# A change to a kernel

A Trainium2 kernel in raw Bass. Each change is traced through the code before it is run; then its result is given, and at the end why.

## The inputs

From the reference program:

~~~python
kernel_name = 'mk_gnn_preln_d1_gnn_r32_729cb2'
~~~

The reference program's inputs, by name, type and shape:

~~~text
x: float32 [3125, 160]
src: int32 [50000]
dst: int32 [50000]
edge_attr_4: float32 [50000, 4]
node_vec1: float32 [3125, 1]
L0_gnn_wm000: float32 [64, 1, 64]
L0_gnn_wm011: float32 [64, 1, 32]
L0_gnn_wm101: float32 [32, 1, 32]
L0_gnn_wm110: float32 [32, 1, 64]
L0_gnn_lm0: float32 [64, 64]
L0_gnn_lm1: float32 [32, 32]
L0_gnn_wu000: float32 [64, 64, 64]
L0_gnn_wu011: float32 [64, 32, 32]
L0_gnn_wu101: float32 [32, 64, 32]
L0_gnn_wu110: float32 [32, 32, 64]
L0_gnn_lu0: float32 [64, 64]
L0_gnn_lu1: float32 [32, 32]
~~~

## The kernel

This version passes the check below. Parts that the changes do not touch are left out, as marked.

~~~python
from contextlib import ExitStack
import numpy as np
import concourse.bass as bass
from concourse import mybir
def gnn_layer(nc, x, src, dst, edge_attr, wm000, wm011, wm101, wm110, lm0, lm1,
              wu000, wu011, wu101, wu110, lu0, lu1, out):
    f32, i32 = mybir.dt.float32, mybir.dt.int32
    ALU, ACT, AX = mybir.AluOpType, mybir.ActivationFunctionType, mybir.AxisListType
    N, D = x.shape
    E = src.shape[0]
    M0, M1 = lm0.shape[0], lm1.shape[0]
    V = 3 * M1
    P = 128
    NB = 25
    B = N // NB
    assert B * NB == N and B <= P and M0 + V == D
    NS = -(-NB // 2)
    REC = 6
    PP, T, W, SPLIT = 121, 16, 8, 2
# ... lines 20 to 30 left out
    NLP = NL + NL % 2
    HALF_L = NLP // 2
# ... lines 33 to 35 left out
    GT = 2
# ... lines 37 to 43 left out
    NSLOT = 8
    NPART = 2
    AHEAD = 2
    ZB, ZS, ZH, TW = D, 2 * D, 2 * D + M1, 2 * D + M1 + V
    ZW = TW + V
    GW = D + M1
# ... lines 50 to 52 left out
    FAN1 = 2 * M0 * M1
    C3 = 1.0 / np.sqrt(3.0)
    C0 = M0 * M0 // P
    C1 = M1 * M1 // P
    NC = C0 + C1
    TQ = 4
# ... lines 59 to 70 stand in the diff
    ctx = ExitStack()
    with ctx:
        def sb(name, shape, dt=f32):
            return ctx.enter_context(nc.sbuf_tensor(name, shape, dt))
        def sem(name):
            return ctx.enter_context(nc.semaphore(name))
        hx_sb = sb("hx_sb", [B, NB, D])
        ident = sb("ident", [P, P])
        gblk_i = sb("gblk_i", [P, NJ * P], i32)
        s = {n: sem(n) for n in (
# ... lines 81 to 86 left out
        h0T_stored = [sem(f"h0T_stored{i}") for i in range(2)]
        early = ExitStack()
        def eb(name, shape, dt=f32):
            return early.enter_context(nc.sbuf_tensor(name, shape, dt))
# ... lines 91 to 99 left out
        WSIZE, RSIZE = T * P, T * NCOMBO * REC
        NWIN = 3
# ... lines 102 to 105 left out
        def recs_of(i):
            lo = NWIN * WSIZE + (2 if i % 2 else i // 2 % 2) * RSIZE
# ... lines 108 to 152 left out
        h1T = eb("h1T", [V, 2, B])
# ... lines 154 to 157 left out
        cps = early.enter_context(nc.psum_tensor("count_prefix", [P, 2, 512], f32))
# ... lines 159 to 167 left out
        psS = early.enter_context(nc.psum_tensor("list_sums", [P, 2, 512], f32))
# ... lines 169 to 176 left out
        with early, nc.Block() as block:
            @block.sync
            def _(sp):
# ... lines 180 to 209 left out
                for k in range(3):
                    rows = slice(k * M1, (k + 1) * M1)
# ... lines 212 to 217 left out
                sp.dma_start(rec_dram[0:DUMP, :].rearrange("t c -> (t c)").rearrange(
                    "(p r f) -> p r f", p=P, f=ZCOL),
                    zeros[:, None, :].broadcast_to([P, pieces, ZCOL])).then_inc(s["zero_sent"], 16)
# ... lines 221 to 227 left out
                hv = h_dram.rearrange("(b p) f -> p b f", p=B)
                tv = table.rearrange("(b p) f -> p b f", p=B)
                for b in range(NB):
# ... lines 231 to 236 stand in the diff
                    if b == 12:
                        sp.wait_ge(s["h_ready"], 2 * NB)
                        for r0, r1 in SPLITS:
                            sp.dma_start(hv[r0:r1, :, :], h_sb[r0:r1, :, :]).then_inc(s["h_stored"], 16)
                            sp.dma_start(tv[r0:r1, :, ZH:TW], h_sb[r0:r1, :, M0:D]).then_inc(s["h_stored"], 16)
                sp.wait_ge(s["h_stored"], 64)
# ... lines 243 to 249 stand in the diff
                pool.memset(src_i[r0:PP, TAIL:EC], NS * 2 * B).then_inc(s["pads_set"], 1)
                pool.memset(dst_i[r0:PP, TAIL:EC], 0).then_inc(s["pads_set"], 1)
                pool.memset(ea[r0:PP, TAIL:EC, :], 0.0).then_inc(s["pads_set"], 1)
# ... lines 253 to 255 left out
                def row(tile, pattern, base, step):
# ... lines 257 to 295 left out
                for i in range(NL + LAG):
                    if i % 2 == 1 and i < NL:
# ... lines 298 to 301 left out
                        cs = slice(i * T, (i + 1) * T)
# ... lines 303 to 325 left out
            def _(act):
# ... lines 327 to 334 left out
                for part, c in ((U0[:, 0:M0], 1 / np.sqrt(M0)), (U0[:, M0:2 * M0 + M1], 1 / np.sqrt(FAN_M)),
                                (U0[:, 2 * M0 + M1:], 1 / np.sqrt(M0)), (U1[:, 0:V], 1 / np.sqrt(M1)),
                                (U1[:, V:2 * V], 1 / np.sqrt(FAN_M)), (U1[:, 2 * V:], 1 / np.sqrt(M1))):
                    act.activation(part, part, ACT.Copy, scale=float(c)).then_inc(s["U_scaled"], 1)
# ... lines 339 to 342 left out
                act.wait_ge(s["means_ready"], NB)
                act.activation(nrm[:, 0, :], sums_x[:, 0, :], ACT.Copy, scale=-1.0 / D).then_inc(s["means_ready"], 1)
                act.wait_ge(s["means_ready"], NB + 1)
# ... lines 346 to 348 left out
                act.wait_ge(s["squares_ready"], NB)
                act.wait_ge(s["consts_made"], 18)
                act.activation(nrm[:, 1, :], sums_x[:, 1, :], ACT.Sqrt, bias=eps[:, 0:1], scale=1.0 / D
                               ).then_inc(s["std_ready"], 1)
                def copy_turned(b):
                    slot = b % 2
# ... lines 355 to 361 stand in the diff
                    slot = b % 2
                    act.wait_ge(s["tab_ready"], b + 1)
                    if b >= TABS:
                        act.wait_ge(tab_stored[b % TABS], 32 * (b // TABS))
                        act.wait_ge(s["x_added"], 2 * (b - TABS) + 2)
                    act.activation(tab[:, b % TABS, :], psTab[0:B, slot, :], ACT.Copy).then_inc(s["tab_copied"], 1)
# ... lines 368 to 399 left out
            def _(pe):
                pe.wait_ge(s["consts_made"], 17)
                pe.wait_ge(s["counts_ready"], 1)
                for i in range(2):
                    part = cnt[:, i * HALF_L:(i + 1) * HALF_L, :].rearrange("p l b -> p (l b)")
                    cols = slice(i * 256, i * 256 + HALF_L * NS)
                    pe.matmul(cps[:, 1, cols], ones[0:PP, :], part, start=True, stop=True)
                    last = pe.matmul(cps[0:PP, 0, cols], lower[0:PP, 0:PP], part, start=True, stop=True)
                last.then_inc(s["prefix_ready"], 1)
                def sum_list(i):
# ... lines 410 to 416 left out
                    for t in range(T):
                        last = pe.matmul(psS[0:n, i % 2, 0:P], recs[:, t * n:(t + 1) * n], wins[:, t * P:(t + 1) * P],
# ... lines 419 to 457 left out
            def _(dve):
# ... lines 459 to 519 left out
                def place_windows():
# ... lines 521 to 540 left out
                    step = ea[:, :, :].rearrange("p t c -> p (t c)")[:, 0:NLP * (NS + 1)].rearrange(
# ... lines 542 to 554 left out
                def build_list(i):
                    cs = slice(i * T, (i + 1) * T)
# ... lines 557 to 561 left out
                    last = dve.tensor_tensor(wins, iw_ps[0:PP, None, :].broadcast_to([PP, T, P]),
# ... lines 563 to 583 left out
                def norms():
                    dve.wait_ge(s["std_ready"], 1)
                    link(dve.reciprocal(nrm[:, 2, :], nrm[:, 1, :]))
                    dve.tensor_tensor(nrm[:, 3, :], nrm[:, 0, :], nrm[:, 2, :], ALU.mult).then_inc(s["norm_ready"], 1)
# ... lines 588 to 597 left out
                            rank_lists(BOUNDS[c], BOUNDS[c + 1])
        def lb(name, shape, dt=f32):
            return ctx.enter_context(nc.sbuf_tensor(name, shape, dt))
# ... lines 601 to 617 stand in the diff
        O = sums.enter_context(nc.sbuf_tensor("O", [P, NSLOT, GT, 2 * B], f32))
        rv = sums.enter_context(nc.sbuf_tensor("rv", [P, 2, GT, 3, M1], f32))
        nodes = sums.enter_context(nc.sbuf_tensor("node_numbers", [P, 2 * B], f32))
        one = sums.enter_context(nc.sbuf_tensor("one", [P, 1], f32))
        gp = sums.enter_context(nc.psum_tensor("G_part", [P, NPART, 512], f32))
        q = {n: sem(n) for n in (
            "numbers_made", "G_zeroed", "G_added", "one_hots", "products", "distances", "G_part_ready",
            "rv_step", "indices_made", "weights_loaded", "weights_scaled")}
        gathered = [sem(f"gathered{i}") for i in range(NSLOT)]
        assert NSLOT % NPART == 0
        LOADS = (0, 4, 16, 40, 80, 130, 180, NG)
        recs_loaded = [sem(f"recs_loaded{i}") for i in range(len(LOADS) - 1)]
        slots_of = rec_dram[0:DUMP, :].rearrange("r (j f) -> (r j) f", f=REC).rearrange(
            "(g p j) f -> p g (j f)", p=P, j=GT)
        n_weights = []
        def load_of(g):
            return [c for c in range(len(LOADS) - 1) if LOADS[c] <= g < LOADS[c + 1]][0]
        with sums, nc.Block() as block:
            @block.sync
            def _(sp):
# ... lines 638 to 641 left out
                wl = q["weights_loaded"]
                sp.dma_start(W110[:, :], wm110[:, 0, :]).then_inc(wl, 16)
                for i in range(2):
                    sp.dma_start(W0[i * M0:(i + 1) * M0, 0:HC, :],
                                 wu000[i * HC:(i + 1) * HC].rearrange("u v w -> v u w")).then_inc(wl, 16)
# ... lines 647 to 666 stand in the diff
                pool.iota(nodes[:, :], pattern=[[1, 2 * B]], base=1, channel_multiplier=0,
                          allow_small_or_imprecise_dtypes=True).then_inc(q["numbers_made"], 1)
                pool.memset(one[:, :], 1.0).then_inc(q["numbers_made"], 1)
                for g in range(NG):
                    slot, turn = g % NSLOT, g // NSLOT
# ... lines 672 to 674 left out
                    for j in range(GT):
                        t = g * GT + j
                        pool.indirect_dma_start(
                            Z[:, slot, j, 0:TW], None, table,
                            bass.IndirectOffsetOnAxis(ap=idx[:, t:t + 1], axis=0)).then_inc(gathered[slot], 16)
            @block.scalar
            def _(act):
                def make_indices(c):
                    act.wait_ge(recs_loaded[c], 16)
                    ts = slice(LOADS[c] * GT, LOADS[c + 1] * GT)
                    act.activation(idx[:, ts], rec_all[:, ts, 1], ACT.Copy).then_inc(q["indices_made"], 1)
                def scaled(dst, of, c):
                    act.activation(dst, of, ACT.Copy, scale=float(c)).then_inc(q["weights_scaled"], 1)
# ... lines 688 to 690 left out
                for g in range(NG):
                    slot, turn = g % NSLOT, g // NSLOT
# ... lines 693 to 704 left out
                    if g == 100:
                        act.wait_ge(q["weights_loaded"], 16 * n_weights[0])
                        scaled(W110[:, :], W110[:, :], C3 / np.sqrt(FAN_M))
                    if g == 110:
                        scaled(W0[:, 0:C0, :], W0[:, 0:C0, :], 1 / np.sqrt(FAN0))
# ... lines 710 to 718 stand in the diff
                    slot, turn = g % NSLOT, g // NSLOT
                    pe.wait_ge(q["one_hots"], g + 1)
                    pe.wait_ge(q["products"], (GT + 2) * (g + 1))
                    if g >= NPART:
                        pe.wait_ge(q["G_added"], g - NPART + 1)
                    for i in range(2):
                        to = gp[0:B, slot % NPART, i * GW:(i + 1) * GW]
                        for j in range(GT):
                            of = O[:, slot, j, i * B:(i + 1) * B]
                            pe.matmul(to, of, Z[:, slot, j, 0:GW], start=j == 0, stop=False)
                            last = pe.matmul(to[:, M0:D], of, Z[:, slot, j, TW:ZW], start=False, stop=j == GT - 1)
                    last.then_inc(q["G_part_ready"], 1)
            @block.vector
            def _(dve):
                dve.memset(G[:, :, :], 0.0).then_inc(q["G_zeroed"], 1)
                dve.wait_ge(q["G_zeroed"], 1)
                def products(g):
                    slot, turn, h = g % NSLOT, g // NSLOT, g % 2
                    zs = Z[:, slot, :, :]
                    vecs = rec_all[:, g * GT:(g + 1) * GT, 2:5].unsqueeze(3).broadcast_to([P, GT, 3, M1])
                    dve.wait_ge(recs_loaded[load_of(g)], 16)
                    dve.wait_ge(gathered[slot], 16 * GT * (turn + 1))
                    dve.tensor_tensor(rv[:, h, :, :, :], zs[:, :, ZH:TW].rearrange("p j (k u) -> p j k u", k=3),
                                      vecs, ALU.mult).then_inc(q["rv_step"], 1)
                    dve.tensor_tensor(zs[:, :, TW:ZW].rearrange("p j (k u) -> p j k u", k=3),
                                      zs[:, :, None, ZS:ZH].broadcast_to([P, GT, 3, M1]), vecs, ALU.mult
                                      ).then_inc(q["products"], 1)
                    for j in range(GT):
                        dve.scalar_tensor_tensor(Z[:, slot, j, 0:D], Z[:, slot, j, ZB:ZS], rec_all[:, g * GT + j, 5:6],
                                                 Z[:, slot, j, 0:D], ALU.mult, ALU.add).then_inc(q["products"], 1)
                    dve.wait_ge(q["rv_step"], g + 1)
                    dve.wait_ge(q["products"], (GT + 2) * g + GT + 1)
                    dve.tensor_reduce(zs[:, :, D:GW], rv[:, h, :, :, :].rearrange("p j k u -> p j u k"), AX.X, ALU.add
                                      ).then_inc(q["products"], 1)
                def add(g, at):
# ... lines 754 to 756 left out
                    part = g % NSLOT % NPART
                    dve.tensor_tensor(G[0:B, bass.ds(at, 1), :], G[0:B, bass.ds(at, 1), :],
                                      gp[0:B, part:part + 1, 0:2 * GW], ALU.add).then_inc(q["G_added"], 1)
                for g in range(AHEAD):
                    products(g)
                for g0 in range(0, NG, NSLOT):
                    m = min(NSLOT, NG - g0)
                    at = nc.values_load_multi_w_load_instructions(
                        gblk_i[0:1, g0:g0 + m], engines=[mybir.EngineType.DVE], min_val=0, max_val=NS - 1,
                        skip_runtime_bounds_check_because="VectorE made it as a count, clamped to NS - 1")[1]
                    for i in range(m):
                        if g0 + i + AHEAD < NG:
                            products(g0 + i + AHEAD)
                        add(g0 + i, at[i])
        up = ExitStack()
        def ub(name, shape):
            return up.enter_context(nc.sbuf_tensor(name, shape, f32))
        Gs = ub("Gs", [B, 2, GW])
        G_nodes = G[:, :, :].rearrange("p s (i f) -> p (s i) f", i=2)
        vT = ub("vT", [M1, 2, B])
        a_sb = ub("agg", [B, 2, D])
        a00 = ub("a00", [B, 2, 2, M0])
# ... lines 779 to 789 stand in the diff
        psO = up.enter_context(nc.psum_tensor("psO", [P, 2, 512], f32))
# ... lines 791 to 804 stand in the diff
            with eng.Fori(0, loops) as i:
                for slot in range(2):
                    step(i * 2 + slot, slot, i * 2 + slot + 1)
            for b in range(2 * loops, NB):
                step(b, b % 2, b + 1 if b + 1 < NB else None)
        def from_second(eng, step):
            step(0, 0)
            loops = (NB - 2) // 2
            with eng.Fori(0, loops) as i:
# ... lines 814 to 819 stand in the diff
        def pairs_free(b):
            return 1 if isinstance(b, int) and b == 0 else b * NQ - NQ + 2
        def vectors(a, slot):
            return a[:, slot, M0:D].rearrange("p (k u) -> p k u", k=3)
        with up, nc.Block() as block:
            @block.scalar
            def _(act):
                act.sem_inc(u["chunks_copied"], 2)
                act.sem_inc(u["prepared"], 1)
                act.sem_inc(u["rows_paired"], VF)
                def stage(b, slot):
                    act.activation(Gs[:, slot, :], G_nodes[0:B, bass.ds(b, 1), :].rearrange("p b f -> p (b f)"),
                                   ACT.Copy).then_inc(u["block_staged"], 1)
                def prepare(b, slot, part):
                    act.wait_ge(u["preparing"], 3 * b + 1 + part)
                    def copy(dst, of):
# ... lines 836 to 841 stand in the diff
                    else:
                        copy(a0T[:, slot, :], psA[:, 1, 0:B])
                def pair(b, slot, r):
                    row = 2 * HC + r
# ... lines 846 to 852 stand in the diff
                def step(b, slot, nxt):
                    for c in range(NQ):
                        act.wait_ge(u["chunks_transposed"], b * NQ + c + 1)
                        act.wait_ge(u["chunks_summed"], b * NQ + c + 1)
                        act.activation(PT[:, c % 2, :, :], psP[:, c % 2, 0:TQ * B].rearrange("p (c n) -> p c n", c=TQ),
                                       ACT.Copy).then_inc(u["chunks_copied"], 1)
                        if c == AGG_AT and nxt is not None:
                            prepare(nxt, 1 - slot, 1)
                        if c == A0T_AT and nxt is not None:
                            prepare(nxt, 1 - slot, 2)
                        if c == GT_AT - 1 and has(b + 2):
                            stage(b + 2, slot)
                        if c == GT_AT and has(b + 2):
                            prepare(b + 2, slot, 0)
                        if nxt is not None:
                            all_pairs(nxt, 1 - slot, range(VA * c // NQ, VA * (c + 1) // NQ))
                    act.wait_ge(u["chunks_summed"], b * NQ + NQ + 2)
                    act.activation(sumT[:, slot, :], psO[:, slot, 0:B], ACT.Copy).then_inc(u["sums_copied"], 1)
                for i in range(2):
                    half = slice(i * M0, (i + 1) * M0)
                    act.activation(fold[half, :], ident[half, half], ACT.Copy).then_inc(u["fold_made"], 1)
# ... lines 874 to 879 left out
                pipelined(act, step)
            @block.tensor
            def _(pe):
                pe.sem_inc(u["chunks_summed"], 2)
                idn = ident[0:B, 0:B]
                def prepare(b, slot, part):
# ... lines 886 to 916 stand in the diff
                    pe.matmul(psO[0:B, slot, P:P + M0], sumT[:, slot, :], fold[:, :], start=True, stop=True
                              ).then_inc(u["out0_ready"], 1)
                def step(b, slot):
# ... lines 920 to 943 stand in the diff
                                                    pairs[:, slot, ch * P:(ch + 1) * P], idn)
                            last.then_inc(u["chunks_transposed"], 1)
                        if c == AGG_AT and nxt is not None:
                            prepare(nxt, 1 - slot, 1)
                        if c == A0T_AT and nxt is not None:
                            prepare(nxt, 1 - slot, 2)
# ... lines 950 to 961 stand in the diff
                            pe.wait_ge(u["chunks_copied"], b * NQ + c + 2)
                            for m in range(TQ):
                                last = sum_chunk(PT[:, (c - 1) % 2, m, :], HC + (c - 1) * TQ + m)
# ... lines 965 to 971 stand in the diff
                from_second(pe, step)
# ... lines 973 to 1004 stand in the diff
                                       ).then_inc(u["vectors_ready"], 1)
                def step(b, slot):
# ... lines 1007 to 1052 stand in the diff
                    dve.wait_ge(u["res_stored"], b + 1)
                    dve.tensor_tensor(res[:, slot, None, 0:M0], psO[0:B, slot, None, P:P + M0], hx_sb[:, at, 0:M0], ALU.add
# ... lines 1055 to 1075 stand in the diff
                sp.sem_inc(u["res_stored"], 2)
                def load_hb(b):
                    for i in range(2):
# ... lines 1079 to 1091 stand in the diff
                    sp.wait_ge(u["vectors_ready"], b + 1)
                    for r0, r1 in SPLITS:
                        sp.dma_start(out_v[r0:r1, bass.ds(b, 1), :], res[r0:r1, slot, None, :]).then_inc(stored[slot], 16)
                    sp.wait_ge(stored[slot], (b - slot) * 16 + 32)
# ... lines 1096 to 1119 stand in the diff
_INS = ["x", "src", "dst", "edge_attr_4"] + ["L0_gnn_" + n for n in (
    "wm000", "wm011", "wm101", "wm110", "lm0", "lm1", "wu000", "wu011", "wu101", "wu110", "lu0", "lu1")]
def kernel(**inputs):
    import concourse.bacc as _bacc
# ... lines 1124 to 1126 left out
    for name in _INS:
        a = np.ascontiguousarray(inputs[name])
        arrays[f"in_{name}"] = a
        args.append(nc.dram_tensor(f"in_{name}", a.shape, mybir.dt.from_np(a.dtype), kind="ExternalInput").ap())
    shape = arrays["in_x"].shape
    args.append(nc.dram_tensor("out", shape, mybir.dt.float32, kind="ExternalOutput").ap())
# ... lines 1133 to 1135 left out
~~~

## The check

Each version is built for the chip and then run in the instruction-level simulator with its race detector on. The run must end, and the outputs must be finite and agree with the reference within bounds. A version can fail by a data race, a semaphore race, a deadlock, NaN or inf, wrong values, a read of memory that it has not written, or a refusal by the build. The simulator fills memory that was never written with NaN and refuses most reads of bytes that still belong to an earlier tile. The race detector takes semaphore waits and drains, with what follows from them, as order. Queue order serves between TensorE's matmuls and transposes, except in the row-tile case below; on another engine it does not order a compute instruction's write after an earlier compute instruction's read, whatever the distance. It also counts as data races, when nothing orders them, two engines on one PSUM bank and 32-partition quadrant, reads included; two matmuls from different row tiles of one tiling mode into one bank and quadrant; and two Pool instructions in which different Q7 cores both read or both write the same 16 partitions, the cores being counted from each operand's start partition. A wait on an engine's compute instruction covers its earlier compute instructions. Most reads of SBUF or PSUM bytes last written under another tensor's name are refused, padding included.

## Change 1, to the kernel above

~~~diff
--- before.py
+++ after.py
@@ -59,12 +59,17 @@
     HC = 16
     VA = M0 - 2 * HC
     VF = 16
-    NTC = NC - HC
+    NTC = C0 - HC
+    UL = P // M1
+    QC = 3 * C1
+    NSUM = HC + QC + NTC
+    HM = M1 // 2
     NQ = NTC // TQ
     assert 2 * M0 == P and NQ * TQ == NTC and VA % (2 * TQ) == 0 and VF % (2 * TQ) == 0
     table = nc.dram_tensor("table", (N, TW), f32, kind="Internal").ap()
     h_dram = nc.dram_tensor("h_dram", (N, D), f32, kind="Internal").ap()
     h0t_dram = nc.dram_tensor("h0t_dram", (NB, M0, B), f32, kind="Internal").ap()
+    h1t_dram = nc.dram_tensor("h1t_dram", (NB, M1, 3, B), f32, kind="Internal").ap()
     rec_dram = nc.dram_tensor("rec_dram", (NROW, WREC), f32, kind="Internal").ap()
     gblk_dram = nc.dram_tensor("gblk_dram", (NJ, P), i32, kind="Internal").ap()
     SPLITS = ((0, 112), (112, B))
@@ -231,6 +236,8 @@
                     slot = b % 2
                     sp.wait_ge(s["hT_copied"], 2 * b + 2)
                     sp.dma_start(h0t_dram[b, :, :], hT[:, slot, :]).then_inc(h0T_stored[slot], 16)
+                    for k in range(3):
+                        sp.dma_start(h1t_dram[b, :, k, :], h1T[k * M1:(k + 1) * M1, slot, :]).then_inc(h0T_stored[slot], 16)
                     sp.wait_ge(s["tab_copied"], b + 1)
                     for r0, r1 in SPLITS:
                         sp.dma_start(tv[r0:r1, b, 0:ZH], tab[r0:r1, b % TABS, 0:ZH]).then_inc(tab_stored[b % TABS], 16)
@@ -243,7 +250,7 @@
                 for i in range(TABS):
                     sp.wait_ge(tab_stored[i], 32 * ((NB + TABS - 1 - i) // TABS))
                 for i in range(2):
-                    sp.wait_ge(h0T_stored[i], 16 * ((NB + 1 - i) // 2))
+                    sp.wait_ge(h0T_stored[i], 64 * ((NB + 1 - i) // 2))
             @block.gpsimd
             def _(pool):
                 r0 = FULL // 32 * 32
@@ -355,7 +362,7 @@
                     act.wait_ge(s["h_turned"], b + 1)
                     if b >= 2:
                         act.wait_ge(s["tab_ready"], b - 1)
-                        act.wait_ge(h0T_stored[slot], 16 * (b // 2))
+                        act.wait_ge(h0T_stored[slot], 64 * (b // 2))
                     act.activation(hT[:, slot, :], psH[0:M0, 0:B], ACT.Copy).then_inc(s["hT_copied"], 1)
                     act.activation(h1T[:, slot, :], psH[0:V, 128:128 + B], ACT.Copy).then_inc(s["hT_copied"], 1)
                 def copy_table(b):
@@ -601,17 +608,17 @@
         G = lb("G", [P, NS, 2 * GW])
         W110 = lb("W110", [M1, M0])
         W0 = lb("W0", [P, NC, M0])
-        W101 = lb("W101", [M0, M1, M1])
-        W011 = lb("W011", [M0, M1, M1])
+        W1 = lb("W1", [P, M1, M1])
         hs = lb("hs", [B, 2, D])
         hb = lb("hb", [P, HC, B])
-        h0T_u = lb("h0T_u", [M0, 2, B])
+        h1b = lb("h1b", [P, C1, 3, B])
+        h0T_u = lb("h0T_u", [P, 2, B])
         hs_in = [sem("hs_in0"), sem("hs_in1")]
         h0T_in = [sem("h0T_in0"), sem("h0T_in1")]
         hb_in = sem("hb_in")
+        h1b_in = [sem("h1b_in0"), sem("h1b_in1")]
         sums = ExitStack()
-        W101_in = sums.enter_context(nc.sbuf_tensor("W101_in", [M0, M1, M1], f32))
-        W011_in = sums.enter_context(nc.sbuf_tensor("W011_in", [M0, M1, M1], f32))
+        W1_in = sums.enter_context(nc.sbuf_tensor("W1_in", [P, M1, M1], f32))
         rec_all = sums.enter_context(nc.sbuf_tensor("rec_all", [P, NT, REC], f32))
         idx = sums.enter_context(nc.sbuf_tensor("idx", [P, NT], i32))
         Z = sums.enter_context(nc.sbuf_tensor("Z", [P, NSLOT, GT, ZW], f32))
@@ -647,20 +654,27 @@
                 sp.dma_start(W0[:, HC:C0, :],
                              wu000[2 * HC:M0].rearrange("u v w -> (u v) w").rearrange("(c p) w -> p c w", p=P)
                              ).then_inc(wl, 16)
-                sp.dma_start(W0[:, C0:NC, :], wu110.rearrange("u v w -> (u v) w").rearrange("(c p) w -> p c w", p=P)
-                             ).then_inc(wl, 16)
-                sp.dma_start(W101_in[:, :, :], wu101.rearrange("u v w -> v u w")).then_inc(wl, 16)
-                sp.dma_start(W011_in[:, :, :], wu011).then_inc(wl, 16)
-                n_weights.append(7)
+                for i in range(UL):
+                    sp.dma_start(W0[i * M1:(i + 1) * M1, C0:NC, :],
+                                 wu110[i * C1:(i + 1) * C1].rearrange("c v w -> v c w")).then_inc(wl, 16)
+                sp.dma_start(W1_in[0:M0, :, :], wu101.rearrange("u v w -> v u w")).then_inc(wl, 16)
+                sp.dma_start(W1_in[M0:P, :, :], wu011).then_inc(wl, 16)
+                n_weights.append(6 + UL)
                 hv = h_dram.rearrange("(b p) f -> p b f", p=B)
                 for i in range(2):
                     sp.dma_start(hb[i * M0:(i + 1) * M0, :, :].rearrange("p u n -> p (u n)")[:, None, :],
                                  h0t_dram[0:1, i * HC:(i + 1) * HC, :].rearrange("b u n -> b (u n)")[None, :, :]
                                  .broadcast_to([M0, 1, HC * B])).then_inc(hb_in, 16)
+                for f in range(2):
+                    for i in range(UL):
+                        sp.dma_start(h1b[i * M1:(i + 1) * M1, f * C1 // 2:(f + 1) * C1 // 2, :, :].rearrange("p c k n -> p (c k n)")[:, None, :],
+                                     h1t_dram[0:1, i * C1 + f * C1 // 2:i * C1 + (f + 1) * C1 // 2].rearrange(
+                                         "b c k n -> b (c k n)")[None, :, :].broadcast_to([M1, 1, C1 // 2 * 3 * B])
+                                     ).then_inc(h1b_in[f], 16)
                 for b in range(2):
                     for r0, r1 in SPLITS:
                         sp.dma_start(hs[r0:r1, b, :], hv[r0:r1, b, :]).then_inc(hs_in[b], 16)
-                    sp.dma_start(h0T_u[:, b, :], h0t_dram[b, :, :]).then_inc(h0T_in[b], 16)
+                    sp.dma_start(h0T_u[M0:P, b, :], h0t_dram[b, :, :]).then_inc(h0T_in[b], 16)
                 sp.wait_ge(wl, 16 * n_weights[0])
             @block.gpsimd
             def _(pool):
@@ -710,9 +724,9 @@
                     if g == 120:
                         scaled(W0[:, C0:NC, :], W0[:, C0:NC, :], C3 / np.sqrt(FAN0))
                     if g == 130:
-                        scaled(W101[:, :, :], W101_in[:, :, :].rearrange("v u w -> v w u"), 1 / np.sqrt(FAN1))
+                        scaled(W1[0:M0, :, :], W1_in[0:M0, :, :].rearrange("v u w -> v w u"), 1 / np.sqrt(FAN1))
                     if g == 140:
-                        scaled(W011[:, :, :], W011_in[:, :, :].rearrange("u v w -> u w v"), 1 / np.sqrt(FAN1))
+                        scaled(W1[M0:P, :, :], W1_in[M0:P, :, :].rearrange("u v w -> u w v"), 1 / np.sqrt(FAN1))
             @block.tensor
             def _(pe):
                 for g in range(NG):
@@ -779,11 +793,12 @@
         a0T = ub("a0T", [P, 2, B])
         pairsT = ub("pairsT", [P, 2, HC, B])
         pairs = ub("pairs", [B, 2, NTC * P])
-        q3 = ub("q3", [B, 3, M1 * M1])
+        a1r = ub("a1_turned", [P, 2, 3, B])
+        qT = ub("vector_pairs", [P, 2, C1, 3, B])
         PT = ub("PT", [P, 2, TQ, B])
         sumT = ub("sumT", [P, 2, B])
         fold = ub("fold", [P, M0])
-        prod = ub("prod", [B, 3, M1, 2, M1])
+        prod = ub("prod", [B, 2, 3, M1, 2, M1])
         vsum = ub("vsum", [B, 2, 3, M1])
         res = ub("res", [B, 2, D])
         psA = up.enter_context(nc.psum_tensor("psA", [P, 2, 512], f32))
@@ -791,14 +806,13 @@
         psT = up.enter_context(nc.psum_tensor("psT", [P, 2, 512], f32))
         psP = up.enter_context(nc.psum_tensor("psP", [P, 2, 512], f32))
         u = {n: sem(n) for n in (
-            "block_staged", "preparing", "prepared", "T_ready", "T_used", "kinds_added", "vsum_ready", "scalars_ready", "vectors_ready", "pairs_by_vector", "pairs_by_pool", "rows_paired", "pool_step",
+            "block_staged", "preparing", "prepared", "T_ready", "T_used", "kinds_added", "vsum_ready", "scalars_ready", "vectors_ready", "pairs_by_vector", "pairs_by_pool", "rows_paired",
             "chunks_transposed", "chunks_copied", "chunks_summed", "res_stored",
             "loads_begun", "fold_made", "sums_copied", "out0_ready",
             "first_rows_paired")}
-        NPREP = 4
+        NPREP = 5
         out_v = out.rearrange("(b p) f -> p b f", p=B)
-        WP = 16
-        AGG_AT, A0T_AT, T011_AT, T_AT, GT_AT = 0, 1, 2, 5, 4
+        AGG_AT, A0T_AT, SECOND_AT, FIRST_AT, GT_AT = 0, 1, 2, 4, 3
         stored = [sem("stored0"), sem("stored1")]
         def pipelined(eng, step):
             loops = (NB - 2) // 2
@@ -814,6 +828,14 @@
                 for n in range(2):
                     step(i * 2 + n + 1, 1 - n)
             for b in range(2 * loops + 1, NB):
+                step(b, b % 2)
+        def from_third(eng, step):
+            step(1, 1)
+            loops = (NB - 3) // 2
+            with eng.Fori(0, loops) as i:
+                for n in range(2):
+                    step(i * 2 + n + 2, n)
+            for b in range(2 * loops + 2, NB):
                 step(b, b % 2)
         def has(b):
             return not isinstance(b, int) or b < NB
@@ -836,6 +858,9 @@
                         act.activation(dst, of, ACT.Copy).then_inc(u["prepared"], 1)
                     if part == 0:
                         copy(vT[:, slot, :], psA[0:M1, 1, 0:B])
+                        if not isinstance(b, int) or b > 1:
+                            act.wait_ge(u["pairs_by_pool"], 2 * b - 2)
+                        copy(a1r[:, slot, :, :].rearrange("p k n -> p (k n)"), psA[:, 1, P:P + 3 * B])
                     elif part == 1:
                         copy(a_sb[:, slot, :], psA[0:B, 0, 0:D])
                         copy(a00[:, slot, :, :], psA[0:B, 0, None, 0:M0].broadcast_to([B, 2, M0]))
@@ -846,7 +871,7 @@
                     act.activation(pairs[:, slot, r * M0:(r + 1) * M0], a_sb[:, slot, 0:M0], ACT.Copy,
                                    scale=hs[:, slot, row:row + 1]).then_inc(u["rows_paired"], 1)
                 def all_pairs(b, slot, rows):
-                    act.wait_ge(u["prepared"], NPREP * b + 3)
+                    act.wait_ge(u["prepared"], NPREP * b + 4)
                     act.wait_ge(hs_in[slot], (b - slot) * 16 + 32)
                     for r in rows:
                         pair(b, slot, r)
@@ -886,31 +911,33 @@
                     if part == 0:
                         pe.wait_ge(u["block_staged"], b + 1)
                         pe.wait_ge(u["prepared"], NPREP * b + 1)
-                        last = pe.transpose(psA[0:M1, 1, 0:B], Gs[:, slot, D:GW], idn)
+                        pe.transpose(psA[0:M1, 1, 0:B], Gs[:, slot, D:GW], idn)
+                        for k in range(3):
+                            of = Gs[:, slot, M0 + k * M1:M0 + (k + 1) * M1]
+                            last = pe.matmul(psA[:, 1, P + k * B:P + (k + 1) * B],
+                                             of.unsqueeze(1).broadcast_to([B, UL, M1]), idn, start=True, stop=True)
                     elif part == 1:
                         pe.wait_ge(u["prepared"], NPREP * b + 2)
                         pe.matmul(psA[0:B, 0, 0:D], idn, Gs[:, slot, 0:D], start=True, stop=False)
                         last = pe.matmul(psA[0:B, 0, 0:M0], vT[:, slot, :], W110[:, :], start=False, stop=True)
                     else:
-                        pe.wait_ge(u["prepared"], NPREP * b + 4)
+                        pe.wait_ge(u["prepared"], NPREP * b + 5)
                         last = pe.transpose(psA[:, 1, 0:B], a00[:, slot, :, :].rearrange("p i v -> p (i v)"), idn)
                     last.then_inc(u["preparing"], 1)
-                def first_products(b, slot):
-                    if not isinstance(b, int) or b > 0:
-                        pe.wait_ge(u["T_used"], 2 * b)
-                    pe.wait_ge(u["prepared"], NPREP * b + 5)
-                    for i in range(2):
-                        last = pe.matmul(psT[0:B, i, :], a0T[0:M0, slot, :],
-                                         W101[:, i * 16:(i + 1) * 16, :].rearrange("p w u -> p (w u)"),
-                                         start=True, stop=True)
-                    last.then_inc(u["T_ready"], 1)
-                def second_products(b, slot):
-                    pe.wait_ge(u["T_used"], 2 * b + 1)
+                def products(b, slot, i):
+                    if not isinstance(b, int) or b > 0 or i > 0:
+                        pe.wait_ge(u["T_used"], 4 * b + 2 * i)
+                    pe.wait_ge(u["prepared"], NPREP * b + 6)
                     pe.wait_ge(h0T_in[slot], (b - slot) * 8 + 16)
-                    for i in range(2):
-                        last = pe.matmul(psT[0:B, i, :], h0T_u[:, slot, :],
-                                         W011[:, i * 16:(i + 1) * 16, :].rearrange("p w v -> p (w v)"),
-                                         start=True, stop=True)
+                    outs = HM * M1 // 2
+                    for part in range(2):
+                        cols = slice(part * outs, (part + 1) * outs)
+                        for kind in (1, 0):
+                            rows = slice(0, M0) if kind else slice(M0, P)
+                            of = a0T if kind else h0T_u
+                            last = pe.matmul(psT[0:B, kind, cols], of[rows, slot, :],
+                                             W1[rows, i * HM + part * HM // 2:i * HM + (part + 1) * HM // 2, :]
+                                             .rearrange("p w u -> p (w u)"), start=True, stop=True)
                     last.then_inc(u["T_ready"], 1)
                 def fold_sums(b, slot):
                     pe.wait_ge(u["sums_copied"], b + 1)
@@ -920,24 +947,19 @@
                     nxt = b + 1 if has(b + 1) else None
                     pe.wait_ge(u["pairs_by_vector"], b + 1)
                     pe.wait_ge(u["scalars_ready"], b + 1)
-                    chunks = iter(range(NC))
+                    chunks = iter(range(NSUM))
                     def sum_chunk(pairs_T, ch):
                         turn = next(chunks)
                         half = slice(turn % 2 * M0, (turn % 2 + 1) * M0)
                         return pe.matmul(psO[half, slot, 0:B], W0[:, ch, :], pairs_T,
-                                         start=turn < 2, stop=turn >= NC - 2)
+                                         start=turn < 2, stop=turn >= NSUM - 2)
                     for c in range(NQ + 1):
                         if c < NQ:
                             pe.wait_ge(u["chunks_copied"], b * NQ + c + 1)
-                            if isinstance(b, int) and b == 0 and 2 * TQ * c < VA:
-                                if 2 * TQ * c < VA - VF:
-                                    pe.wait_ge(u["rows_paired"], VF + 2 * TQ * (c + 1))
-                                else:
-                                    pe.wait_ge(u["first_rows_paired"], 1)
-                            elif 2 * TQ * c < VA:
-                                pe.wait_ge(u["rows_paired"], VA * b + 2 * TQ * (c + 1))
+                            if isinstance(b, int) and b == 0 and 2 * TQ * c >= VA - VF:
+                                pe.wait_ge(u["first_rows_paired"], 1)
                             else:
-                                pe.wait_ge(u["pairs_by_pool"], b + 2)
+                                pe.wait_ge(u["rows_paired"], VA * b + 2 * TQ * (c + 1) + VF * (isinstance(b, int) and b == 0))
                             for m in range(TQ):
                                 ch = c * TQ + m
                                 last = pe.transpose(psP[:, c % 2, m * B:(m + 1) * B],
@@ -950,12 +972,15 @@
                         if c == GT_AT and has(b + 2):
                             pe.wait_ge(u["pairs_by_vector"], b + 2)
                             prepare(b + 2, slot, 0)
-                        if c == T011_AT:
-                            second_products(b, slot)
-                        if nxt is not None and c == T_AT:
-                            first_products(nxt, 1 - slot)
+                        if c == SECOND_AT:
+                            products(b, slot, 1)
+                        if nxt is not None and c == FIRST_AT:
+                            products(nxt, 1 - slot, 0)
                         for ch in range(HC * c // (NQ + 1), HC * (c + 1) // (NQ + 1)):
                             sum_chunk(pairsT[:, slot, ch, :], ch)
+                        pe.wait_ge(u["pairs_by_pool"], 2 * b + 2)
+                        for at in range(QC * c // (NQ + 1), QC * (c + 1) // (NQ + 1)):
+                            sum_chunk(qT[:, slot, at // 3, at % 3, :], C0 + at // 3)
                         if c == 1 and (not isinstance(b, int) or b > 0):
                             fold_sums(b - 1, 1 - slot)
                         if c > 0:
@@ -965,7 +990,7 @@
                             last.then_inc(u["chunks_summed"], 1)
                 for part in range(3):
                     prepare(0, 0, part)
-                first_products(0, 0)
+                products(0, 0, 0)
                 pe.wait_ge(u["pairs_by_vector"], 1)
                 prepare(1, 1, 0)
                 pe.wait_ge(u["fold_made"], 2)
@@ -973,32 +998,25 @@
                 fold_sums(NB - 1, (NB - 1) % 2)
             @block.gpsimd
             def _(pool):
-                pool.sem_inc(u["pairs_by_pool"], 1)
                 def make_pairs(b, slot):
                     pool.wait_ge(u["prepared"], NPREP * b + 3)
-                    pool.wait_ge(hs_in[slot], (b - slot) * 16 + 32)
-                    pool.wait_ge(u["pairs_by_pool"], b + 1)
-                    a, h = a_sb[:, slot, :], hs[:, slot, :]
-                    for k in range(3):
-                        lo = M0 + k * M1
-                        pool.tensor_tensor(q3[:, k, :].rearrange("p (u v) -> p u v", v=M1),
-                                           h[:, lo:lo + M1].unsqueeze(2).broadcast_to([B, M1, M1]),
-                                           a[:, None, lo:lo + M1].broadcast_to([B, M1, M1]), ALU.mult
-                                           ).then_inc(u["pool_step"], 1)
-                def sum_pairs(b, slot):
-                    pool.wait_ge(u["pool_step"], 4 * b + 3)
-                    pool.tensor_tensor(q3[:, 0, :], q3[:, 0, :], q3[:, 1, :], ALU.add).then_inc(u["pool_step"], 1)
-                    pool.wait_ge(u["pool_step"], 4 * b + 4)
-                    pool.wait_ge(u["chunks_summed"], pairs_free(b))
-                    pool.tensor_tensor(pairs[:, slot, VA * M0:NTC * P], q3[:, 0, :], q3[:, 2, :], ALU.add
-                                       ).then_inc(u["pairs_by_pool"], 1)
-                def add_kinds(b):
-                    pool.wait_ge(u["T_used"], 2 * b + 2)
-                    pool.tensor_tensor(prod[:, :, 0:WP, 0, :], prod[:, :, 0:WP, 0, :], prod[:, :, 0:WP, 1, :], ALU.add
+                    for f in range(2):
+                        pool.wait_ge(h1b_in[f], b * 64 + 64)
+                        if f == 0:
+                            pool.wait_ge(u["chunks_summed"], pairs_free(b))
+                        cs = slice(f * C1 // 2, (f + 1) * C1 // 2)
+                        pool.tensor_tensor(qT[:, slot, cs, :, :].rearrange("p c k n -> p c (k n)"),
+                                           h1b[:, cs, :, :].rearrange("p c k n -> p c (k n)"),
+                                           a1r[:, slot, None, :, :].rearrange("p c k n -> p c (k n)").broadcast_to([P, C1 // 2, 3 * B]),
+                                           ALU.mult).then_inc(u["pairs_by_pool"], 1)
+                def add_kinds(b, slot, i):
+                    pool.wait_ge(u["T_used"], 4 * b + 2 * i + 2)
+                    ws = slice(i * HM, (i + 1) * HM)
+                    pool.tensor_tensor(prod[:, slot, :, ws, 0, :], prod[:, slot, :, ws, 0, :], prod[:, slot, :, ws, 1, :], ALU.add
                                        ).then_inc(u["kinds_added"], 1)
                 def finish_vectors(b, slot):
                     pool.wait_ge(u["res_stored"], b + 1)
-                    pool.wait_ge(u["vsum_ready"], 2 * b + 3)
+                    pool.wait_ge(u["vsum_ready"], b + 1)
                     pool.tensor_tensor(res[:, slot, None, M0:D].rearrange("p b (u k) -> p b u k", k=3),
                                        vsum[:, slot, :, :].rearrange("p k u -> p u k")[:, None, :, :],
                                        hx_sb[:, bass.ds(b, 1), M0:D].rearrange("p b (u k) -> p b u k", k=3), ALU.add
@@ -1007,46 +1025,42 @@
                     last = isinstance(b, int) and b == NB - 1
                     if not last:
                         make_pairs(b + 1, 1 - slot)
-                    if not isinstance(b, int) or b > 0:
-                        finish_vectors(b - 1, 1 - slot)
-                    add_kinds(b)
-                    if not last:
-                        sum_pairs(b + 1, 1 - slot)
+                    if not isinstance(b, int) or b > 1:
+                        finish_vectors(b - 2, slot)
+                    for i in range(2):
+                        add_kinds(b, slot, i)
                 make_pairs(0, 0)
-                sum_pairs(0, 0)
-                from_second(pool, step)
+                step(0, 0)
+                from_third(pool, step)
+                finish_vectors(NB - 2, (NB - 2) % 2)
                 finish_vectors(NB - 1, (NB - 1) % 2)
             @block.vector
             def _(dve):
                 dve.sem_inc(u["scalars_ready"], 2)
-                dve.sem_inc(u["vsum_ready"], 1)
                 def make_pairs(b, slot):
-                    dve.wait_ge(u["prepared"], NPREP * b + 5)
+                    dve.wait_ge(u["prepared"], NPREP * b + 6)
                     dve.wait_ge(hb_in, b * 32 + 32)
                     dve.wait_ge(u["chunks_summed"], pairs_free(b))
                     dve.tensor_tensor(pairsT[:, slot, :, :], hb[:, :, :],
                                       psA[:, 1, None, 0:B].broadcast_to([P, HC, B]),
                                       ALU.mult).then_inc(u["pairs_by_vector"], 1)
-                def vector_products(b, slot, kind):
-                    dve.wait_ge(u["T_ready"], 2 * b + 2 - kind)
-                    if kind:
-                        dve.wait_ge(hs_in[slot], (b - slot) * 16 + 32)
-                        dve.wait_ge(u["vsum_ready"], 2 * b + 1)
-                    of = vectors(hs if kind else a_sb, slot)
-                    dve.tensor_tensor(
-                        prod[:, :, :, kind, :],
-                        psT[0:B, :, :].rearrange("p i (w c) -> p (i w) c", c=M1)[:, None, :, :].broadcast_to(
-                            [B, 3, M1, M1]),
-                        of.unsqueeze(2).broadcast_to([B, 3, M1, M1]), ALU.mult).then_inc(u["T_used"], 1)
+                def vector_products(b, slot, i):
+                    dve.wait_ge(u["T_ready"], 2 * b + i + 1)
+                    ws = slice(i * HM, (i + 1) * HM)
+                    for kind in (1, 0):
+                        if kind:
+                            dve.wait_ge(hs_in[slot], (b - slot) * 16 + 32)
+                            if not isinstance(b, int) or b > 1:
+                                dve.wait_ge(u["vsum_ready"], b - 1)
+                        of = vectors(hs if kind else a_sb, slot)
+                        dve.tensor_tensor(
+                            prod[:, slot, :, ws, kind, :],
+                            psT[0:B, kind, :].rearrange("p (w c) -> p w c", c=M1)[:, None, :, :].broadcast_to(
+                                [B, 3, HM, M1]),
+                            of.unsqueeze(2).broadcast_to([B, 3, HM, M1]), ALU.mult).then_inc(u["T_used"], 1)
                 def vector_sums(b, slot):
-                    dve.wait_ge(u["T_used"], 2 * b + 2)
-                    dve.tensor_reduce(vsum[:, slot, :, WP:M1],
-                                      prod[:, :, WP:M1, :, :].rearrange("p k w i c -> p k w (i c)"),
-                                      AX.X, ALU.add).then_inc(u["vsum_ready"], 1)
-                def last_sums(b, slot):
-                    dve.wait_ge(u["kinds_added"], b + 1)
-                    dve.tensor_reduce(vsum[:, slot, :, 0:WP], prod[:, :, 0:WP, 0, :],
-                                      AX.X, ALU.add).then_inc(u["vsum_ready"], 1)
+                    dve.wait_ge(u["kinds_added"], 2 * b + 2)
+                    dve.tensor_reduce(vsum[:, slot, :, :], prod[:, slot, :, :, 0, :], AX.X, ALU.add).then_inc(u["vsum_ready"], 1)
                 def finish(b, slot):
                     at = bass.ds(b, 1)
                     dve.wait_ge(u["out0_ready"], b + 1)
@@ -1055,21 +1069,22 @@
                                       ).then_inc(u["scalars_ready"], 1)
                 def step(b, slot):
                     last = isinstance(b, int) and b == NB - 1
-                    vector_products(b, slot, 1)
+                    vector_products(b, slot, 0)
                     if not last:
                         make_pairs(b + 1, 1 - slot)
-                    vector_products(b, slot, 0)
-                    vector_sums(b, slot)
+                    vector_products(b, slot, 1)
                     if not isinstance(b, int) or b > 0:
+                        vector_sums(b - 1, 1 - slot)
                         finish(b - 1, 1 - slot)
-                    last_sums(b, slot)
                 make_pairs(0, 0)
                 dve.wait_ge(hs_in[0], 32)
                 dve.tensor_tensor(pairs[:, 0, (VA - VF) * M0:VA * M0].rearrange("p (u v) -> p u v", v=M0),
                                   hs[:, 0, M0 - VF:M0].unsqueeze(2).broadcast_to([B, VF, M0]),
                                   a_sb[:, 0, None, 0:M0].broadcast_to([B, VF, M0]), ALU.mult
                                   ).then_inc(u["first_rows_paired"], 1)
-                from_second(dve, step)
+                step(0, 0)
+                from_third(dve, step)
+                vector_sums(NB - 1, (NB - 1) % 2)
                 finish(NB - 1, (NB - 1) % 2)
             @block.sync
             def _(sp):
@@ -1079,13 +1094,18 @@
                         rows = h0t_dram[bass.ds(b, 1), i * HC:(i + 1) * HC, :].rearrange("b u n -> b (u n)")
                         sp.dma_start(hb[i * M0:(i + 1) * M0, :, :].rearrange("p u n -> p (u n)")[:, None, :],
                                      rows[None, :, :].broadcast_to([M0, 1, HC * B])).then_inc(hb_in, 16)
+                def load_h1b(b, f):
+                    for i in range(UL):
+                        rows = h1t_dram[bass.ds(b, 1), i * C1 + f * C1 // 2:i * C1 + (f + 1) * C1 // 2].rearrange("b c k n -> b (c k n)")
+                        sp.dma_start(h1b[i * M1:(i + 1) * M1, f * C1 // 2:(f + 1) * C1 // 2, :, :].rearrange("p c k n -> p (c k n)")[:, None, :],
+                                     rows[None, :, :].broadcast_to([M1, 1, C1 // 2 * 3 * B])).then_inc(h1b_in[f], 16)
                 def load_h(b, slot):
                     for r0, r1 in SPLITS:
                         sp.dma_start(hs[r0:r1, slot, None, :],
                                      h_dram.rearrange("(b p) f -> p b f", p=B)[r0:r1, bass.ds(b, 1), :]
                                      ).then_inc(hs_in[slot], 16)
                 def load_h0T(b, slot):
-                    sp.dma_start(h0T_u[:, slot, None, :],
+                    sp.dma_start(h0T_u[M0:P, slot, None, :],
                                  h0t_dram[bass.ds(b, 1), :, :].rearrange("b u n -> u b n")).then_inc(h0T_in[slot], 16)
                 def store(b, slot):
                     sp.wait_ge(u["scalars_ready"], b + 3)
@@ -1096,24 +1116,31 @@
                     sp.sem_inc(u["res_stored"], 1)
                 def step(b, slot):
                     if has(b + 2):
-                        sp.wait_ge(u["rows_paired"], b * VA + VA)
-                        sp.sem_inc(u["loads_begun"], 1)
-                        sp.wait_ge(u["pairs_by_pool"], b + 2)
-                        sp.sem_inc(u["loads_begun"], 1)
-                        sp.wait_ge(u["T_used"], 2 * b + 1)
-                        sp.sem_inc(u["loads_begun"], 1)
-                        load_h(b + 2, slot)
+                        for f in range(2):
+                            sp.wait_ge(u["pairs_by_pool"], 2 * b + 3 + f)
+                            sp.sem_inc(u["loads_begun"], 1)
+                            load_h1b(b + 2, f)
                         sp.wait_ge(u["pairs_by_vector"], b + 2)
                         sp.sem_inc(u["loads_begun"], 1)
                         load_hb(b + 2)
                         sp.wait_ge(u["T_ready"], 2 * b + 2)
                         sp.sem_inc(u["loads_begun"], 1)
                         load_h0T(b + 2, slot)
-                    if not isinstance(b, int) or b > 0:
-                        store(b - 1, 1 - slot)
+                        sp.wait_ge(u["rows_paired"], b * VA + VA)
+                        sp.sem_inc(u["loads_begun"], 1)
+                        sp.wait_ge(u["T_used"], 4 * b + 3)
+                        sp.sem_inc(u["loads_begun"], 1)
+                        load_h(b + 2, slot)
+                    if not isinstance(b, int) or b > 1:
+                        store(b - 2, slot)
+                for f in range(2):
+                    sp.wait_ge(u["pairs_by_pool"], 1 + f)
+                    load_h1b(1, f)
                 sp.wait_ge(u["pairs_by_vector"], 1)
                 load_hb(1)
-                from_second(sp, step)
+                step(0, 0)
+                from_third(sp, step)
+                store(NB - 2, (NB - 2) % 2)
                 store(NB - 1, (NB - 1) % 2)
                 sp.wait_ge(stored[0], 32 * ((NB + 1) // 2))
                 sp.wait_ge(stored[1], 32 * (NB // 2))
~~~

### Trace

1. The hunks, in order.
 - Constants: NTC 24→16, plus UL, QC, NSUM, HM; NQ 6→4; new DRAM `h1t_dram`.
 - Block 1: three more stores per `b` on `h0T_stored`, whose waits go 16→64.
 - Long-lived tensors: `W1` joins W101/W011, `h0T_u` grows to P partitions, `h1b` and `h1b_in[2]` are new; `W1_in` is in `sums`.
 - Block 2: `wu110` in UL DMAs, `h1b` loads, `h0T_u[M0:P]`, scaling into `W1`.
 - Block 3 tensors: `a1r`, `qT`, doubled `prod`; `q3` removed; NPREP=5; new `from_third`.
 - ScalarE and TensorE: `prepare` fills `a1r` through psA bank 1; `products` replaces two functions; `sum_chunk` takes 56 chunks.
 - GpSimd and VectorE: products into `qT`, kinds per half, sums one step later.
 - Sync: `load_h1b`, reordered loads, store delayed by two, `from_third`.

2. Sizes. 2*M0==P gives M0=64; the old 16-output slices of 512 columns give M1=32, so D=160, GW=192, C0=32, C1=8, NC=40. NTC=16, NQ=4, VA=32, UL=4, QC=24, NSUM=16+24+16=56. The new assert arguments hold: 4*4==16, 32%8==0, 16%8==0.

3. Is there SBUF room in block 3? Printed long-lived tensors take 52352+168B bytes plus 512 per NJ, and the `up` tensors 71680+400B. At B=128 the sum is 196736+512·NJ, against about 208 KiB = 212992. NJ would have to reach 32 to overflow; that is `gblk_i` with 4096 group entries. NG is not printed, but eight load bounds running up to 180 suggest a few hundred. No refusal is seen here.

4. Block 1 counts. Each `b` sends one h0T store and three h1 stores, 64 in total. ScalarE waits `64 * (b // 2)` before overwriting the slot: b=2 waits 64, b=24 waits 768. The closing waits are 64·13 and 64·12, which match 13 even and 12 odd blocks. The DRAM writes all land before block 2 reads them.

5. Block 2 weights. DMAs on `wl`: 1+2+1+4+2=10, and `n_weights` is 6+UL=10. Partition i*32+v, chunk c of W0 holds u=8i+c, and `h1b` partition block i, chunk c holds the same u, so `qT` pairs with W0[C0+c]. In `products`, kind 1 uses W1 rows 0:64 with `a0T` and kind 0 rows 64:128 with `h0T_u`. Do different row tiles meet in a bank? Kind is also the psT bank index, so each row tile keeps its own bank.

6. `prepared` starts at 1. Part 0 takes it to 5b+3 (vT, a1r), part 1 to 5b+5 and part 2 to 5b+6. GpSimd waits 5b+3, `all_pairs` 5b+4, part 2 5b+5, `products` 5b+6: all match. The three new matmuls end at column 128+3B≤512, inside bank 1. Their `start=True` clears bits, not the transpose's data, as the Trainium skill's PSUM page states. ScalarE's overwrite of `a1r` for b waits pairs_by_pool 2b-2, which is the product of b-2.

7. `qT` and `h1b`. GpSimd's first half waits `pairs_free(b)`=4b-2, all sums through step b-2, so the slot is free. TensorE reads after 2b+2. Each `h1b` half gets 4·16=64 per block, against the wait 64b+64. Reload for b+2 waits 2b+3+f, exactly half f of make_pairs(b+1). The GpSimd operands are SBUF, start at partition 0, and have equal shapes [P,4,3B].

8. psT and prod. T_used order is (i0,k1),(i0,k0),(i1,k1),(i1,k0). products(b,1) waits 4b+2 and products(b+1,0) waits 4b+4, so no bank is rewritten under a VectorE read. `prod[slot]` waits vsum_ready b-1, the sum of b-2. vector_sums(b) waits kinds_added 2b+2, which also follows finish_vectors(b-2) on GpSimd, so `vsum` is free. `load_h` waits T_used 4b+3, the last `hs` read.

9. Rows at b=0: c=0 waits 24, c=1 waits 32, c=2 and 3 take `first_rows_paired`; ScalarE supplies VF+16=32. A middle step b=5 waits 160+8(c+1), with 8 rows per ScalarE trip. The sums per step total 56, with starts at turns 0,1 and stops at 54,55.

10. Loop ranges. `from_second` had loops=(25-2)//2=11 and b=2i+n+1, so the runtime loop covered 1..22 and Python ran 23 and 24. `from_third` has loops=(25-3)//2=11 and b=2i+n+2, so the runtime loop covers 2..23 and after it Python runs only 24. Does any user depend on b+2 existing? `has(b)` returns `not isinstance(b, int) or b < NB`, hence True for every loop register value. VectorE and GpSimd touch only b+1, which is 24 at b=23. TensorE keeps `from_second`.

11. Sync now uses `from_third` and tests `if has(b + 2)`. First trips: b=2 loads block 4; a middle trip b=12 loads 14. At i=10, n=1, b=23: waits pairs_by_pool 49 and 50, met by make_pairs(24), so there is no stall. Then `load_h1b(25, f)` reads `h1t_dram[bass.ds(25, 1), ...]`, whose first dimension is 25 with last index 24. `load_hb(25)` and `load_h0T(25, 1)` likewise read past `h0t_dram`. `load_h(25, 1)` addresses block 25 of `h_dram`, beyond its N rows. pairs_by_vector 25, T_ready 48, rows_paired 768 and T_used 95 are all reached, so no wait holds any of these loads back. Nothing in the kernel guards them.

12. Would the stray loads alter results? Their destinations have been consumed for block 24 or belong to the unused slot, so values would survive. The fault is the access itself, reading beyond each DRAM tensor on the loop's last trip.

13. Forecast. No earlier race, count mismatch or cycle was found. The out-of-bounds DRAM reads are certain on every schedule, first at `load_h1b(25, 0)`. A build-time range check could object sooner, but no printed line shows one, so an out-of-bounds access is the likelier report.

Verdict before the run: it reads memory that it has not written, or goes out of bounds (chance of passing: 5 in 100).

### Result

The version was refused by the build.

~~~text
AssertionError: matmul: the stationary operand (lhsT) lowers to [[384, 125], [0, 4], [1, 32]], which must be a [K, M] pattern with exactly one free dimension (got 3 dims including the partition dim); slice or rearrange lhsT so its free dims merge (the compiler back end: "RHS AP can only have one free dimension")
  line 1160, in kernel: gnn_layer(nc, *args)
  line 906, in gnn_layer: @block.tensor
  line 992, in _: prepare(0, 0, part)
  line 917, in prepare: last = pe.matmul(psA[:, 1, P + k * B:P + (k + 1) * B],
~~~

## Trying a fix

The build refuses the stationary operand of the matmul in `prepare(0, 0, 0)`: [[384, 125], [0, 4], [1, 32]] is 125 partitions with two free dimensions, a zero step of UL = 4 and M1 = 32 columns. The added `of.unsqueeze(1).broadcast_to([B, UL, M1])` makes them, and a step of 0 cannot merge with a step of 1. The repair must put the 32 turned rows on all four partition groups from one-dimensional slices. Four matmuls per `k`, each writing `psA` at partition `i * M1`, do so without a new tensor or semaphore. No other printed stationary operand repeats columns. Separately, step 11 holds: `from_third` reaches b = 23, so sync asks for block 25. With `(NB - 4) // 2` the loop ends at 21, and Python's `has` judges 22 to 24.

~~~diff
--- before.py
+++ after.py
@@ -832,5 +832,5 @@
         def from_third(eng, step):
             step(1, 1)
-            loops = (NB - 3) // 2
+            loops = (NB - 4) // 2
             with eng.Fori(0, loops) as i:
                 for n in range(2):
@@ -915,6 +915,7 @@
                         for k in range(3):
                             of = Gs[:, slot, M0 + k * M1:M0 + (k + 1) * M1]
-                            last = pe.matmul(psA[:, 1, P + k * B:P + (k + 1) * B],
-                                             of.unsqueeze(1).broadcast_to([B, UL, M1]), idn, start=True, stop=True)
+                            for i in range(UL):
+                                last = pe.matmul(psA[i * M1:(i + 1) * M1, 1, P + k * B:P + (k + 1) * B],
+                                                 of, idn, start=True, stop=True)
                     elif part == 1:
                         pe.wait_ge(u["prepared"], NPREP * b + 2)
~~~

Each stationary operand is now [125, 32] with one free dimension, and the outputs start at partitions 0, 32, 64 and 96, so the same 128 rows are filled. All use one row tile and open and close their own group; `preparing` still counts once. Sync's runtime trips now load at most block 23, and Python loads 24. The risks are a refusal of the output at partition 96, and races or build refusals in the reworked block 3 that the first message hid. Chance of passing: 77 in 100.

The patched version passed the check.

The run confirms that twelve slice matmuls build and give right values; the patched version was not run on a chip. The patch cures the refusal without new order and gives up three wide matmuls for twelve narrow ones. No run tested the `(NB - 4) // 2` hunk alone, so it is not proven. "No other printed stationary operand repeats columns" is loose: `a00` stores its columns twice, but with no zero step.

## Why change 1 failed

Outside DoubleRow, a stationary operand may have one free dimension, and these two would merge only where the outer step equals the inner step times its count, here 32. The rule of one free dimension comes from the message. Before the change, plain slices such as `Gs[:, slot, D:GW]` and stored copies such as `a00` kept to it.

The second fault's rule is that a register loop whose step loads or stages block `b + 2` must end where that block still exists, since `has` is true for every register. `from_second` kept sync's loop at 22 or below.

On a chip. The build refuses this version, so no program exists and nothing reaches a chip.

The trace in hindsight. Step 6 missed the fault. It checked the `prepared` counts, the column end and the effect of `start=True` for the three new matmuls, but never lowered their stationary operand to steps and counts. The printed shapes were enough to do so. Step 7 checked shapes for GpSimd operands only.

Steps 10 and 11 hold: 11 loops take b to 23, and `has(b)` is true for a register, so block 25 would be asked for. This second fault never ran, since the build stopped first, so no run shows how the check would report it. Step 13 was wrong to call the reads certain for this version and to expect an out-of-bounds report, since the build refused it first. The patched version does not have it: `(NB - 4) // 2` is 10, the loop ends at 21, and Python runs 22 to 24.

Step 3's B=128 was only a bound; the message gives 125, so its total becomes 195032 bytes plus 512 per NJ.

To carry over. When a change passes a broadcast or rearranged view as a matmul's stationary operand, lower it to step and count pairs and confirm that the free dimensions merge into one, before tracing semaphores or loop ends.
